# A change to a kernel

A Trainium2 kernel in raw Bass. Each change is traced through the code before it is run; then its result is given, and at the end why.

## The inputs

The reference program's inputs, by name, type and shape:

~~~text
x: float32 [64, 64, 128]
ctx_1024: float32 [64, 64, 128]
mask_Bx1x1xS2_bf1: bool [64, 1, 1, 64]
g_xattn: float32 [2]
g_ffn: float32 [2]
L0_xattn_Wq: float32 [128, 128]
L0_xattn_bq: float32 [128]
L0_xattn_Wqa: float32 [128, 16]
L0_xattn_bqa: float32 [16]
L0_xattn_Wk: float32 [128, 128]
L0_xattn_bk: float32 [128]
L0_xattn_Wka: float32 [128, 16]
L0_xattn_bka: float32 [16]
L0_xattn_Wv: float32 [128, 128]
L0_xattn_bv: float32 [128]
L0_xattn_Wt: float32 [128, 128]
L0_xattn_bt: float32 [128]
L0_xattn_Wp: float32 [128, 128]
L0_xattn_bp: float32 [128]
L0_ffn_W_router: float32 [128, 8]
L0_ffn_b_router: float32 [8]
L0_ffn_W1: float32 [8, 128, 512]
L0_ffn_b1: float32 [8, 512]
L0_ffn_W2: float32 [8, 512, 128]
L0_ffn_b2: float32 [8, 128]
L1_xattn_Wq: float32 [128, 128]
L1_xattn_Wk: float32 [128, 128]
L1_xattn_Wv: float32 [128, 128]
L1_xattn_Wo: float32 [128, 128]
L1_ffn_router_w: float32 [8, 128]
L1_ffn_w1: float32 [8, 128, 512]
L1_ffn_w2: float32 [8, 512, 128]
~~~

## The kernel

This version passes the check below. Parts that the changes do not touch are left out, as marked.

~~~python
from contextlib import ExitStack
import concourse.bass as bass
from concourse import mybir
ALU = mybir.AluOpType
ACT = mybir.ActivationFunctionType
F32 = mybir.dt.float32
F16 = mybir.dt.float16
U32 = mybir.dt.uint32
I32 = mybir.dt.int32
U8 = mybir.dt.uint8
AX = mybir.AxisListType.X
ds = bass.ds
P = 128
D = 128
SEQ = 64
NB = 64
NTOK = NB * SEQ
NT = NTOK // P
CT_TILES = 4
CHUNK = CT_TILES * P
NC = NTOK // CHUNK
NP = NC // 2
CB = CHUNK // SEQ
H, DH = 16, 8
HP = H // 2
HG = 4
E, FF, TOPK = 8, 512, 2
FC = FF // P
SLOTS = NTOK * TOPK
TILE = 256
CAP = NTOK + TILE
ROW16 = 2 * D + 2
TILES = (SLOTS // TILE + E, SLOTS // TILE)
FIX0 = E * CAP
XS_ROWS = E * CAP + E * TILE
DUMMY = SLOTS
Y_ROWS = SLOTS + 2 * E * TILE
WSCALE = 256.0
EPS = 1e-5
BIG = 3.0e38
QK_PARTS = ((0, 1, 0), (0, 0, 1))
QK_ROWS = 3 * HG * DH
QK_SCALE = (float(DH) ** -0.5, 1.0)
MASKED = -60000.0
STORED = 32
XS_LEAD = 8
def bc(ap, axis, n):
# ... lines 48 to 54 stand in the diff
            return ctx.enter_context(nc.sbuf_tensor(name, shape, dt))
        def sem(name):
            return ctx.enter_context(nc.semaphore(name))
        xs = [nc.dram_tensor(f"xs{l}", [XS_ROWS, ROW16], F16).ap() for l in range(2)]
        ys = [nc.dram_tensor(f"ys{l}", [Y_ROWS, D], F32).ap() for l in range(2)]
        qk_dram = [nc.dram_tensor(n, [NC, QK_ROWS, HG, CHUNK], F16).ap() for n in ("q_parts", "k_parts")]
        nmax_dram = nc.dram_tensor("max_rows", [2, HG, HG, HG * CHUNK], F16).ap()
        mask_dram = nc.dram_tensor("mask_row", [NT, P], F16).ap()
        X = sb("X", [P, NT, D])
        XN = sb("XN", [P, NT, D])
        W = sb("W", [P, 11, D])
        wq, wqT, wk, wkT, wv, wtT, wp, wq1T, wk1T, wv1T, wo1T = (W[:, i, :] for i in range(11))
        wa = sb("wa", [P, 2, H])
        wr = sb("wr", [P, 2, E])
        bcol = sb("bcol", [P, 4])
        bacol = sb("bacol", [P, 2])
        bprow = sb("bprow", [1, D])
        brb = sb("brb", [P, E])
# ... lines 73 to 85 left out
        id_tok = sb("id_tok", [P, NT, TOPK], U32)
# ... lines 87 to 99 left out
        oh = sb("oh", [P, TOPK, NT, E])
# ... lines 101 to 106 left out
        wgt = sb("wgt", [P, NT, TOPK])
        adr = sb("adr", [P, TOPK, NT])
        adr_i = sb("adr_i", [P, TOPK, NT], U32)
        pack = sb("pack", [P, 2, CT_TILES, TOPK, ROW16], F16)
# ... lines 111 to 138 left out
        def at(kb, shape, dt=F32):
            size = {F32: 4, U32: 4, F16: 2}[dt]
            n = 1
            for s in shape:
                n *= s
            a = int(kb * 256)
            assert a + n * size // 4 <= WORK // 4, (kb, shape)
            v = work[:, a:a + n * size // 4]
            if dt is not F32:
                v = v.bitcast(dt)
            names = "abcdef"[:len(shape)]
            if len(shape) > 1:
                v = v.rearrange(f"p ({' '.join(names)}) -> p {' '.join(names)}",
                                **{k: s for k, s in zip(names[1:], shape[1:])})
            return v
# ... lines 154 to 164 left out
        wka_bk = at(81, [32])
        wqqa = at(81.25, [32])
        wtp = at(82, [D])
        wqp = at(82.5, [D])
        crow = at(83, [D])
        btq = at(83.5, [2])
        qb = at(83.75, [2])
        kb16 = at(84, [H])
        pq = at(84.25, [NB])
        pkv = at(84.5, [NB])
        smx = at(84.75, [H])
        ssum = at(84.85, [16])
        srec = at(84.95, [16])
        uT = at(85.5, [2, CHUNK])
        w1raw = at(90, [2, FF])
        padt = at(94, [E, 2, ROW16], F16)
        b2b = at(104, [E * D])
        xin = at(0, [XS_LEAD, 2, ROW16], F16)
# ... lines 183 to 189 stand in the diff
        p16 = at(40, [2, 2, 1024], F16)
        q3 = at(32, [2, HG, CHUNK], F16)
        k3 = w2[:, 0:3 * HG * CHUNK // 2].bitcast(F16).rearrange("p (u r n) -> p u r n", u=3, r=HG)
        rmaxq = at(48, [2, CT_TILES, H])
        nmax = at(48.5, [CT_TILES * H])
        nmax16 = at(48.75, [2, CT_TILES * H], F16)
        nmaxT = at(49, [P], F16)
        orec = at(49.25, [32])
        onorm = at(49.5, [2, HP * 2 * DH])
        oT = at(50.5, [2, P])
        v9h = at(68, [2, CT_TILES, H, 2, DH + 1], F16)
        v9l = at(72.5, [2, CT_TILES, H, 2, DH + 1], F16)
        xnT1 = at(40, [2, CHUNK])
        qk16 = w1l[:, 0:8 * CHUNK].rearrange("p (u w h n) -> p u w h n", u=2, w=2, h=2)
        w1raw1 = w2[:, 3 * HG * CHUNK // 2:3 * HG * CHUNK // 2 + 2 * FF].rearrange("p (u n) -> p u n", u=2)
        pexp = XN[:, NT // 2:NT, :].rearrange("p (u t) d -> p u (t d)", u=2)
        PS = ctx.enter_context(nc.psum_tensor("PS", [P, 8, 512], F32))
        PF = PS[:, :, :].rearrange("p b n -> p (b n)")
# ... lines 208 to 210 left out
        x_in = [sem(f"x_in{c}") for c in range(NC)]
        pool_step = sem("pool_step")
        consts = sem("consts")
        dve_step = sem("dve_step")
        fold_ps, fold_sb = sem("fold_ps"), sem("fold_sb")
        xn_done = sem("xn_done")
        xt_ps, xt_done = sem("xt_ps"), sem("xt_done")
        c_ps, c_done = sem("c_ps"), sem("c_done")
        soft = {k: sem(f"soft_{k}") for k in ("logits", "shifted", "exp", "weights", "wT", "blocks", "pooled",
                                              "pooled_sb", "projected", "head_prod")}
        gsem = {k: sem(f"g_{k}") for k in ("moving", "ps", "sb")}
        v_ps, u_done = sem("v_ps"), sem("u_done")
        att_ps, x1_done = sem("att_ps"), sem("x1_done")
        gates = sem("gates")
        fold_in = sem("fold_in")
        rt = [{k: sem(f"r{l}_{k}") for k in ("xn", "xT", "xT_sb", "logits", "lg", "mask", "rank",
                                             "rank_read", "ranked", "count", "packed")} for l in range(2)]
        total, table, gap, gap_exp = (sem(f"r_{k}") for k in ("total", "table", "gap", "exp"))
        scat = [[sem(f"scat{l}_{u}") for u in range(2)] for l in range(2)]
        tails = sem("tails")
        zero, filled = sem("zero"), sem("filled")
# ... lines 232 to 238 stand in the diff
               ("stored", XS_LEAD))}
        rounds = [TILES[l] // XS_LEAD for l in range(2)]
        before = [0, rounds[0]]
        y_in = [sem(f"y_in{u}") for u in range(2)]
        x_ff = [sem(f"x_ff{l}") for l in range(2)]
        xn3, x3t_ps, x3t_sb = sem("xn3"), sem("x3t_ps"), sem("x3t_sb")
        qk_ps, qk_hi, qk_lo = sem("qk_ps"), sem("qk_hi"), sem("qk_lo")
        qk_out = [sem(f"qk_out{u}") for u in range(2)]
        mask_rows, mask_T, mask_sb, mask_out = (sem(f"mask_{k}") for k in ("rows", "T", "sb", "out"))
        blank = sem("blank")
        qk_in = [sem(f"qk_in{u}") for u in range(2)]
        qm_in = [sem(f"qm_in{u}") for u in range(2)]
        q_blank, k_blank = sem("q_blank"), sem("k_blank")
        n_out = sem("n_out")
        n_in = sem("n_in")
        v9_ps, v9_sb, v9_lo = sem("v9_ps"), sem("v9_sb"), sem("v9_lo")
        s_ps, s_max = sem("s_ps"), sem("s_max")
        n_ready, nT_ps, nT_sb = sem("n_ready"), sem("nT_ps"), sem("nT_sb")
        st_ps, p_done, p_hi, p_lo = sem("st_ps"), sem("p_done"), sem("p_hi"), sem("p_lo")
# ... lines 258 to 263 stand in the diff
                engine.wait_ge(s, value)
        def expert_tiles(engine, l, step):
            for q in range(XS_LEAD):
                step(0, q)
            with engine.Fori(1, TILES[l] // XS_LEAD) as i:
                for q in range(XS_LEAD):
                    step(i, q)
        def tiles(c):
            return slice(c * CT_TILES, (c + 1) * CT_TILES)
        def cols(c):
            return slice(c * CHUNK, (c + 1) * CHUNK)
        def pair(p):
            return slice(2 * p * CT_TILES, (2 * p + 2) * CT_TILES)
        def slots(l, c):
            return tiles(c if l == 0 else c % 4)
        NW = 12
        ORDER = [s_.split() for s_ in (
            "load 0/load 1/load 2/load 3/logits 0 0/load 4/weights 0 0/load 5/pool 0 0/split 0/load 6/load 7/heads 0 0/"
            "logits 0 1/split 1/keys 0/weights 0 1/logits 1 0/split 2/pool 0 1/split 3/weights 1 0/heads 0 1/split 4/"
# ... lines 283 to 286 left out
        ORDER = [(s_[0], int(s_[1]), int(s_[-1])) for s_ in ORDER]
# ... lines 288 to 290 left out
        QK_STORES = 6 * 16
# ... lines 292 to 297 left out
        def chunk_at(g, lead):
            k, rest = divmod(g - lead, CT_TILES)
            return k if rest == 0 and 0 <= k < NC else None
# ... lines 301 to 304 left out
        def _(pool):
            n = [0]
            def then(ins):
                n[0] += 1
                ins.then_inc(pool_step, 1)
                pool.wait_ge(pool_step, n[0])
# ... lines 311 to 324 left out
            then(g.memset(hmask[:], 1.0))
# ... lines 326 to 330 left out
            then(g.affine_select(out=hmask[:], in_=hmask[:], compare_op=ALU.is_ge, fill=0.0, base=0,
                                 pattern=[[-DH, H]], channel_multiplier=1))
            g.affine_select(out=hmask[:], in_=hmask[:], compare_op=ALU.is_ge, fill=0.0, base=DH - 1,
                            pattern=[[DH, H]], channel_multiplier=-1)
            g.iota(expert_i[:], [[CAP, E]], base=0, channel_multiplier=0)
            g.iota(rev_i[:], [[-1, E]], base=E, channel_multiplier=0)
            g.iota(id_tok[:], [[TOPK * P, NT], [1, TOPK]], base=0, channel_multiplier=TOPK)
# ... lines 338 to 340 left out
            then(g.iota(eidx_i[:, 1, 0:TILES[1]], [[1, E], [0, TILES[1] // E]], base=0, channel_multiplier=0))
# ... lines 342 to 351 left out
            g.tensor_copy(pid[:, :, :, D:D + 1], id_pad[:, 0:E, :].unsqueeze(3)).then_inc(consts, 1)
            def scatter(l, c, parts=range(CT_TILES)):
                pool.wait_ge(rt[l]["packed"], c + 1)
                pool.wait_ge(rt[l]["ranked"], c // 2 + 1)
                for s in parts:
                    for k in range(TOPK):
                        T = c * CT_TILES + s
                        g.indirect_dma_start(xs[l], bass.IndirectOffsetOnAxis(adr_i[:, k, T:T + 1], 0),
                                             pack[:, c % 2, s, k, :], None).then_inc(scat[l][c % 2], 16)
            def experts(l):
                def step(i, q):
                    pool.wait_ge(ff["yrow"][q % 2], (i + before[l]) * (XS_LEAD // 2) + q // 2 + 1)
                    g.tensor_tensor(turn[:, q:q + 1], lane[0:1, :], lane[0:1, :], ALU.mult).then_inc(ff["turn"][0], 1)
                    for u in range(2):
                        g.indirect_dma_start(
                            ys[l], bass.IndirectOffsetOnAxis(xin[:, q, u, :].bitcast(U32)[:, D:D + 1], 0),
                            yrow[:, q, u, :], None).then_inc(ff["stored"][q], 16)
                expert_tiles(pool, l, step)
# ... lines 370 to 377 stand in the diff
            pool.wait_ge(filled, 16 * (E + 1))
            for step in range(NT + 19):
                if step < NT:
                    pool.wait_ge(p_hi, step + 1)
                    if step >= 2:
                        pool.wait_ge(av_ps, step - 1)
                    g.tensor_tensor(p16[:, step % 2, 1, :], pexp[:, step % 2, :], p16[:, step % 2, 0, :],
                                    ALU.subtract).then_inc(p_lo, 1)
                p_, rest = divmod(step - 19, 2 * CT_TILES)
                if 0 <= p_ < NP:
                    scatter(1, 2 * p_ + rest // CT_TILES, (rest % CT_TILES,))
            pool.wait_ge(table, 2)
            for u in range(2):
                pool.wait_ge(scat[1][u], 16 * CT_TILES * TOPK * (NC // 2))
            for q in range(E - 1):
                g.indirect_dma_start(fixs[:, q, :], None, xs[1][0:FIX0, :],
                                     bass.IndirectOffsetOnAxis(fixadr_i[:, q:q + 1], 0)).then_inc(fix_read, 16)
            experts(1)
        def load_rows(sp, l, i_tile, q):
            for u in range(2):
                r = sp.value_load(rows_i[0:1, ds(i_tile * 2 + u, 1)], min_val=0, max_val=XS_ROWS - P)
                sp.dma_start(xin[:, q, u, :], xs[l][ds(r, P), :]).then_inc(ff["xin"][q], 16)
        def y_rows(l, c):
            return ys[l][c * CHUNK * TOPK:(c + 1) * CHUNK * TOPK, :].rearrange("(s p k) d -> p s (k d)", p=P, k=TOPK)
        x_rows = A["x"].rearrange("(t p) d -> p t d", p=P)
        c_rows = A["ctx"].rearrange("(t p) d -> p t d", p=P)
        out_rows = out.rearrange("(t p) d -> p t d", p=P)
        @block.sync
        def _(sp):
            for c in range(NC):
                t = slice(c * CT_TILES, (c + 1) * CT_TILES)
                sp.dma_start(X[:, t, :], x_rows[:, t, :]).then_inc(x_in[c], 16)
                if c == 0:
                    sp.dma_start(W[:], A["W"].rearrange("w i o -> i w o")).then_inc(w_in, 16)
                    sp.dma_start(wa[:], A["wa"].rearrange("w i o -> i w o")).then_inc(w_in, 16)
                    sp.dma_start(wr[:], A["wr"].rearrange("w i o -> i w o")).then_inc(w_in, 16)
                    sp.dma_start(bcol[:], A["bcol"]).then_inc(w_in, 16)
                    sp.dma_start(bacol[:], A["bacol"]).then_inc(w_in, 16)
                    sp.dma_start(bprow[:], A["bp"]).then_inc(w_in, 16)
                    sp.dma_start(brb[:], A["br"].partition_broadcast(P)).then_inc(w_in, 16)
                    sp.dma_start(b1[:], A["b1"]).then_inc(w_in, 16)
                    sp.dma_start(b2b, A["b2"].partition_broadcast(P)).then_inc(w_in, 16)
                    sp.dma_start(g4[:], A["g"].partition_broadcast(P)).then_inc(w_in, 16)
                    sp.dma_start(mask_u8[:], A["mask"]).then_inc(w_in, 16)
                    sp.dma_start(w2[:].rearrange("p (e c d) -> p e c d", e=E, c=FC),
                                 A["w2_0"].rearrange("e (c p) d -> p e c d", p=P)).then_inc(w_in, 16)
                sp.dma_start(ctx_tok[:, t, :], c_rows[:, t, :]).then_inc(x_in[c], 16)
            sp.wait_ge(zero, 1)
            for e in range(E + 2):
# ... lines 427 to 429 left out
                if e < E:
                    if e >= 2:
                        sp.wait_ge(w1_lo[0], e - 1)
                    sp.dma_start(w1raw[:, e % 2, :], A["w1_0"][e]).then_inc(w1_in[0][e % 2], 16)
            sp.dma_start(nmax_dram.rearrange("t j b n -> (t j b n)").rearrange("(p m n) -> p m n", p=P, m=2),
                         bc(zrow[:, 0:D * 2], 1, 2)).then_inc(filled, 16)
            sp.wait_ge(table, 1)
            sp.wait_ge(consts, 3)
            for e in range(E):
                r = sp.value_load(tail_i[0:1, e:e + 1], min_val=0, max_val=XS_ROWS - TILE)
                sp.dma_start(xs[0][ds(r, TILE), :].rearrange("(u p) n -> p u n", p=P), padt[:, e, :, :]).then_inc(tails, 16)
            sp.wait_ge(tails, 16 * E)
            sp.wait_ge(spare, 16)
            for u in range(2):
                sp.wait_ge(scat[0][u], 16 * CT_TILES * TOPK * (NC // 2))
            def experts(l):
                def step(i, q):
                    wait(sp, ff["stored"][q], (i + before[l]) * STORED)
                    load_rows(sp, l, i * XS_LEAD + q, q)
                expert_tiles(sp, l, step)
# ... lines 450 to 462 stand in the diff
            sp.wait_ge(mask_rows, 1)
            sp.dma_start(mask_dram, mask16[:]).then_inc(mask_out, 16)
            def blocks(dst, which, c, s_):
                for j in range(HG):
                    sp.dma_start(dst[j:QK_ROWS:HG, c % 2, j, :, :], qk_dram[which][c, j:QK_ROWS:HG]).then_inc(s_, 16)
            def load(c):
                u = c % 2
                sp.wait_ge(k_blank, u + 1)
                if c >= 2:
                    sp.wait_ge(s_ps, CT_TILES * (c - 1))
                if c >= 3:
                    sp.wait_ge(st_ps, CT_TILES * (c - 2))
                sp.dma_start(k3[0:QK_ROWS, c % 3, :, :], qk_dram[1][c]).then_inc(qk_in[u], 16)
                sp.dma_start(q3[0:QK_ROWS, u, :, :], qk_dram[0][c]).then_inc(qk_in[u], 16)
                blocks(kmask, 1, c, qk_in[u])
                row = mask_dram[tiles(c), :].rearrange("s p -> (s p)").unsqueeze(0).unsqueeze(1)
                sp.dma_start(kmask[96:97, u, :, :, :].rearrange("o j r n -> o (j r) n"),
                             row.broadcast_to([1, H, CHUNK])).then_inc(qk_in[u], 16)
# ... lines 481 to 493 left out
                    sp.wait_ge(st_ps, CT_TILES * (c - 1))
                sp.wait_ge(n_out, 32 * (c + 1))
                sp.dma_start(qmask[96:104, c % 2, :, :, :].rearrange("p j r n -> p j (r n)"),
                             nmax_dram.rearrange("t j b n -> (t j) b n")).then_inc(n_in, 16)
            def w1_load(e):
                if e >= 2:
                    sp.wait_ge(w1_lo[1], e - 1)
                sp.dma_start(w1raw1[:, e % 2, :], A["w1_1"][e]).then_inc(w1_in[1][e % 2], 16)
            for c in range(NC):
                if c == 0:
                    for ahead in (2, 3, 4, 5):
                        y_load(0, ahead)
                elif c % 2 == 0 and c + 5 < NC:
                    y_load(0, c + 4)
                    y_load(0, c + 5)
                for n, which in enumerate((1, 0)):
                    sp.wait_ge(qk_lo, 2 * c + n + 1)
                    for third, part in enumerate(QK_PARTS[which]):
# ... lines 512 to 523 stand in the diff
                load_blocks(c)
                load_max(c)
                if c + 2 < NC:
                    load(c + 2)
                w1_load(c)
# ... lines 529 to 535 stand in the diff
            sp.wait_ge(fix_kept, 16)
            for u in range(2):
                sp.wait_ge(scat[1][u], 16 * CT_TILES * TOPK * (NC // 2))
# ... lines 539 to 547 stand in the diff
            t = nc.tensor
            def mm(o, lhsT, rhs, start=True, stop=True):
                return t.matmul(o, lhsT, rhs, start=start, stop=stop, skip_group_check=True)
            pe.wait_ge(w_in, 16 * NW)
            pe.wait_ge(consts, 1)
            pe.wait_ge(fold_in, 2)
            mm(PS[:, 4, 0:H], wqT, wa[:, 0, :])
            mm(PS[:, 4, D:2 * D], wtT, wp)
            mm(PS[:, 4, 2 * D:3 * D], wqT, wp)
            mm(PS[0:1, 5, 0:D], btq[:, 0:1], wp)
            mm(PS[:, 5, D:D + 1], wa32[:, 0, :, :].rearrange("p j h -> p (j h)"), bcol[:, 0:1]).then_inc(fold_ps, 1)
            def q_logits(c):
                pe.wait_ge(xt_done, c + 1)
                pe.wait_ge(fold_sb, 1)
                j = 32 * (c % 4)
                mm(PS[j:j + 32, 6 + c // 4, :], wqqa, xnT[:, cols(c)]).then_inc(soft["logits"], 1)
            def load(c):
                pe.wait_ge(xn_done, c + 1)
                if XT_PREV[c] is not None:
                    pe.wait_ge(xt_done, XT_PREV[c] + 1)
                for s in range(CT_TILES):
                    ins = t.transpose(PS[:, XT_BANK[c], s * P:(s + 1) * P], XN[:, c * CT_TILES + s, :], ident[:])
                ins.then_inc(xt_ps, 1)
                pe.wait_ge(x_in[c], 32)
                if CT_PREV[c] is not None:
                    pe.wait_ge(c_done, CT_PREV[c] + 1)
                for s in range(CT_TILES):
                    ins = t.transpose(PS[:, CT_BANK[c], s * P:(s + 1) * P], ctx_tok[:, c * CT_TILES + s, :], ident[:])
                ins.then_inc(c_ps, 1)
                q_logits(c)
# ... lines 578 to 657 left out
            for step, m, n in ORDER:
                if step == "load":
                    load(m)
                elif step == "weights":
                    weights_transposed(m, n)
                elif step == "pool":
                    pool_(m, n)
                elif step == "keys":
                    keys(m)
                elif step == "choose":
                    route_rank(0, m)
                for c in (2 * m, 2 * m + 1):
                    if step == "values":
                        values(c)
                    elif step == "attend":
                        attended(c)
                    elif step == "route":
                        route_transposed(0, c)
                if step == "route":
                    route_logits(0, 2 * m)
                    route_logits(0, 2 * m + 1)
            route_total(0)
            def experts(l):
# ... lines 681 to 687 stand in the diff
                    pe.wait_ge(f["xin"][q], (i + i0) * 32 + 32)
                    wait(pe, f["xT_sb"][v], m)
                    o = PS[:, v, 0:TILE].bitcast(F16).rearrange("p (h u n) -> p h u n", h=2, u=2)
                    for u in range(2):
                        for h in range(2):
                            ins = t.transpose(o[:, h, u, :], xin[:, q, u, h * D:(h + 1) * D], ident16[:])
                    ins.then_inc(f["xT"][v], 1)
                def up(i, q, e):
                    v, m = q % 2, (i + i0) * (XS_LEAD // 2) + q // 2
                    pe.wait_ge(f["xT_sb"][v], m + 1)
                    wait(pe, f["hid"][v], m)
                    for c in range(FC):
                        o = PF[:, (2 + 2 * v) * 512 + c * TILE:(2 + 2 * v) * 512 + (c + 1) * TILE]
                        for k, (w, h) in enumerate(((w1h, 0), (w1h, 1), (w1l, 0))):
                            ins = mm(o, w[:, ds(e * FF + c * P, P)], xgT[:, v, h, :], start=k == 0, stop=k == 2)
                    ins.then_inc(f["up"][v], 1)
                def down(i, q, e):
                    v, m = q % 2, (i + i0) * (XS_LEAD // 2) + q // 2
# ... lines 706 to 712 left out
                def expert(tile):
                    return pe.value_load(eidx_i[0:1, l, ds(tile, 1)], min_val=0, max_val=E - 1)
                def round_(i, first, last):
                    for q in range(XS_LEAD):
                        if q < XS_LEAD - 1:
                            gather(i, q + 1)
                        elif not last:
                            gather(i + 1, 0)
                        up(i, q, expert(i * XS_LEAD + q))
                        if q >= 1:
                            down(i, q - 1, expert(i * XS_LEAD + q - 1))
                        elif not first:
                            down(i - 1, XS_LEAD - 1, expert(i * XS_LEAD - 1))
                n = TILES[l] // XS_LEAD
                gather(0, 0)
                round_(0, True, False)
                with pe.Fori(1, n - 1) as i:
                    round_(i, False, False)
# ... lines 731 to 736 stand in the diff
                pe.wait_ge(xn3, c + 1)
                if c >= 2:
                    pe.wait_ge(x3t_sb, c - 1)
                for s in range(CT_TILES):
                    ins = t.transpose(PS[:, c % 2, s * P:(s + 1) * P], XN[:, c * CT_TILES + s, :], ident[:])
                ins.then_inc(x3t_ps, 1)
                if c >= 2:
                    pe.wait_ge(qk_lo, 2 * (c - 1))
                mm(PS[:, BANK_K[c % 2], :], wk1T, ctT[:, cols(c)]).then_inc(qk_ps, 1)
                pe.wait_ge(x3t_sb, c + 1)
                mm(PS[:, BANK_Q[c % 2], :], wq1T, xnT1[:, c % 2, :]).then_inc(qk_ps, 1)
            def scores(T):
                c, s = T // CT_TILES, T % CT_TILES
                if s == 0:
                    pe.wait_ge(qk_in[c % 2], 16 * QK_LOADS * (c // 2 + 1))
                if T >= 1:
                    pe.wait_ge(s_max, T)
                for b in range(2):
                    q_ = slice(s * P + b * SEQ, s * P + (b + 1) * SEQ)
                    for r in range(HG):
                        ins = mm(PF[b * SEQ:(b + 1) * SEQ, r * 256:(r + 1) * 256], q3[0:97, c % 2, r, q_],
                                 kmask[0:97, c % 2, :, r, q_])
                ins.then_inc(s_ps, 1)
            def scores_by_key(T):
# ... lines 761 to 766 left out
                for b in range(2):
                    q_ = slice(s * P + b * SEQ, s * P + (b + 1) * SEQ)
                    for r in range(HG):
                        ins = mm(PF[b * SEQ:(b + 1) * SEQ, 1024 + r * 256:1024 + (r + 1) * 256],
                                 k3[0:104, c % 3, r, q_], qmask[0:104, c % 2, :, r, q_])
                ins.then_inc(st_ps, 1)
            def weigh(T):
# ... lines 774 to 779 left out
                for hp in range(HP):
                    for k, (h, v) in enumerate(((0, v9h), (0, v9l), (1, v9h))):
# ... lines 782 to 798 left out
            for g in range(G0, G1):
# ... lines 800 to 830 left out
                if k is not None:
                    pe.wait_ge(v9_lo, min(2 * k + 6, NC))
                    route_rank(1, k)
                k = pair_at(g, 15)
                if k is not None:
                    pe.wait_ge(v9_lo, min(2 * k + 5, NC))
# ... lines 837 to 847 left out
        def _(act):
# ... lines 849 to 851 left out
            def load(c):
                act.wait_ge(xt_ps, c + 1)
                a.activation(xnT[:, cols(c)], PS[:, XT_BANK[c], :], ACT.Copy).then_inc(xt_done, 1)
                act.wait_ge(c_ps, c + 1)
                a.activation(ctT[:, cols(c)], PS[:, CT_BANK[c], :], ACT.Copy).then_inc(c_done, 1)
# ... lines 857 to 865 left out
            for step, m, n in ORDER:
                half = slice(n * 512, (n + 1) * 512)
                if step == "load":
                    load(m)
                elif step == "logits":
                    act.wait_ge(soft["shifted"], 2 * m + n + 1)
                    a.activation(se[:, half], sl[:, half], ACT.Exp, scale=float(DH) ** -0.5).then_inc(soft["exp"], 1)
# ... lines 873 to 882 left out
                elif step == "choose":
                    route_exp(0, m)
            def experts(l):
                f, i0 = ff, before[l]
                act.wait_ge(table, l + 1)
                def step(i, q):
                    v, m = q % 2, (i + i0) * (XS_LEAD // 2) + q // 2
                    act.wait_ge(f["up"][v], m + 1)
                    wait(act, f["y"][v], m)
                    b = 2 + 2 * v
                    if l == 0:
                        e = act.value_load(eidx_i[0:1, l, ds(i * XS_LEAD + q, 1)], min_val=0, max_val=E - 1)
                        for c in range(FC):
                            ins = a.activation(hid[:, v, c, :], PF[:, b * 512 + c * TILE:b * 512 + (c + 1) * TILE],
                                               ACT.Relu, bias=b1[:, ds(e * FC + c, 1)], scale=1 / WSCALE)
                    else:
                        ins = a.activation(hid[:, v, :, :].rearrange("p c n -> p (c n)"), banks(b, 1024),
                                           ACT.Gelu, scale=1 / WSCALE)
# ... lines 901 to 906 stand in the diff
                act.wait_ge(x3t_ps, c + 1)
                a.activation(xnT1[:, c % 2, :], PS[:, c % 2, :], ACT.Copy).then_inc(x3t_sb, 1)
                for n, (which, bank) in enumerate(((1, BANK_K), (0, BANK_Q))):
                    act.wait_ge(qk_ps, 2 * c + n + 1)
                    if c >= 2:
                        act.wait_ge(qk_out[c % 2], QK_STORES * (c // 2))
                    a.activation(qk16[:, c % 2, which, 0, :], PS[:, bank[c % 2], :], ACT.Copy, scale=QK_SCALE[which])\
                        .then_inc(qk_hi, 1)
            act.wait_ge(mask_sb, 1)
            for g in range(G0, G1):
                T = g
                if 0 <= T < NT:
                    act.wait_ge(st_ps, T + 1)
                    if T >= 2:
                        act.wait_ge(p_lo, T - 1)
                    a.activation(pexp[:, T % 2, :], banks(2, 1024), ACT.Exp, bias=mask_bias[:, T:T + 1]).then_inc(p_done, 1)
                    act.wait_ge(p_done, T + 1)
                    if T >= 2:
# ... lines 925 to 927 left out
                if 0 <= T < NT:
# ... lines 929 to 931 left out
                    for h2 in range(2):
                        ph = slice(h2 * 64, h2 * 64 + 64)
# ... lines 934 to 941 left out
                        act.wait_ge(n_out, 32 * k)
                    a.activation(nmaxT, PS[:, 7, 0:P // 2].bitcast(F16), ACT.Copy).then_inc(nT_sb, 1)
                k = chunk_at(g, -2)
                if k is not None:
                    act.wait_ge(v9_ps, k + 1)
                    act.wait_ge(blank, 1)
                    if k >= 2:
                        act.wait_ge(av_ps, CT_TILES * (k - 1))
                    for hb in range(2):
                        ph = slice(hb * 64, hb * 64 + 64)
                        ins = a.activation(v9h[ph, k % 2, :, :, hb, 0:DH].rearrange("p s h d -> p (s h) d"),
                                           PS[ph, 7, :].rearrange("p (n d) -> p n d", d=DH), ACT.Copy)
                    ins.then_inc(v9_sb, 1)
                for half in range(2):
                    k = pair_at(g, 15 + half)
                    if k is not None:
                        route_xT(1, 2 * k + half)
                k = pair_at(g, 17)
# ... lines 960 to 965 stand in the diff
            v_ = nc.vector
            def link(ins):
                n[0] += 1
                ins.then_inc(dve_step, 1)
                dve.wait_ge(dve_step, n[0])
            def tt(o, x, y, op):
                return v_.tensor_tensor(o, x, y, op)
            def norm(t, slot, done):
                w = t.stop - t.start
                for T in range(t.start, t.stop):
                    ins = v_.bn_stats(stats[:, T, :], X[:, T, :])
                link(ins)
                for T in range(t.start, t.stop):
                    ins = v_.bn_aggr(mv[:, T, :], stats[:, T, :])
                link(ins)
                x, y, z = nwt[:, 0, 0:w], rstd[:, t], nwt[:, 1, 0:w]
                link(v_.tensor_scalar(x, mv[:, t, 1], EPS, None, ALU.add))
                link(v_.tensor_scalar(z.bitcast(I32), x.bitcast(I32), 1, None, ALU.arith_shift_right))
                link(v_.tensor_scalar(y.bitcast(I32), z.bitcast(I32), -1.0, float(0x5F3759DF), ALU.mult, ALU.add))
                for _ in range(3):
# ... lines 986 to 988 left out
                for s in range(w):
                    T = t.start + s
                    ins = v_.tensor_scalar(XN[:, slot + s, :], X[:, T, :], mv[:, T, 0:1], rstd[:, T:T + 1],
# ... lines 992 to 994 left out
            def split_w1(l, raw, e):
                dve.wait_ge(w1_in[l][e % 2], 16 * (e // 2 + 1))
                o = slice(e * FF, (e + 1) * FF)
# ... lines 998 to 1004 left out
            def load(c):
                dve.wait_ge(x_in[c], 32)
                norm(tiles(c), tiles(c).start, xn_done)
                if c == 0:
                    dve.wait_ge(fold_ps, 1)
                    dve.wait_ge(gates, 1)
                    v_.tensor_copy(wqqa[:, 0:H], PS[:, 4, 0:H])
                    v_.tensor_scalar(wtp, PS[:, 4, D:2 * D], gt[:, 0:1], None, ALU.mult)
                    v_.tensor_scalar(wqp, PS[:, 4, 2 * D:3 * D], gt[:, 0:1], None, ALU.mult)
                    v_.tensor_scalar(wka_bk, wa32[:, 1, 0, :], bcol[:, 1:2], None, ALU.mult)
                    link(tt(crow[0:1, :], PS[0:1, 5, 0:D], bprow[:], ALU.add))
                    v_.tensor_scalar(crow[0:1, :], crow[0:1, :], gt[0:1, 0:1], None, ALU.mult)
                    tt(qb[:, 0:1], PS[:, 5, D:D + 1], bacol[:, 0:1], ALU.add).then_inc(fold_sb, 1)
            def shift(r, a):
                half = slice(a * 512, (a + 1) * 512)
# ... lines 1020 to 1025 left out
                else:
                    dve.wait_ge(soft["logits"], NC + a + 1)
# ... lines 1028 to 1031 left out
            def weights(r, a):
                e3 = se[:, a * 512:(a + 1) * 512].rearrange("p (g l) -> p g l", l=SEQ)
                g_ = slice(a * CB, (a + 1) * CB)
# ... lines 1035 to 1038 left out
            def weight_blocks(r, a):
                dve.wait_ge(soft["wT"], 2 * r + a + 1)
                for hb in range(2):
                    ph = slice(hb * 64, hb * 64 + 64)
                    o = w2blk.rearrange("p (a j s) b h -> p a s j b h", a=2, j=4)[ph, a, :, :, hb, :]
# ... lines 1044 to 1046 left out
            def heads(r, a):
                dst, bias = ((pq, bcol[:, 0:1]), (pkv, bcol[:, 1:2]))[r]
                b_ = slice(a * NB // 2, (a + 1) * NB // 2)
# ... lines 1050 to 1068 left out
            def residual(c):
                dve.wait_ge(att_ps, c + 1)
                x = X[:, tiles(c), :].rearrange("p s d -> p (s d)")
# ... lines 1072 to 1077 left out
            def route_lg(l, c):
                t = tiles(c)
# ... lines 1080 to 1105 left out
            def route_rows(l, p):
# ... lines 1107 to 1113 left out
                link(tt(b2, oh[:, :, t, :], bc(a_, 1, TOPK), ALU.mult))
# ... lines 1115 to 1117 left out
            def route_pack(l, c):
                t, u = tiles(c), c % 2
                if c >= 2:
                    dve.wait_ge(scat[l][u], 16 * CT_TILES * TOPK * (c // 2))
# ... lines 1122 to 1178 left out
            for step, m, a in ORDER:
                if step == "load":
                    load(m)
# ... lines 1182 to 1216 left out
            def experts(l):
                f, i0 = ff, before[l]
# ... lines 1219 to 1224 left out
                def result(i, q):
                    v, m = q % 2, (i + i0) * (XS_LEAD // 2) + q // 2
                    dve.wait_ge(f["y"][v], m + 1)
                    if not (isinstance(i, int) and i + i0 == 0):
                        dve.wait_ge(f["turn"][0], (i + i0 - 1) * XS_LEAD + q + 1)
                        dve.wait_ge(f["stored"][q], (i + i0) * STORED)
# ... lines 1231 to 1234 left out
                    else:
                        ins = v_.tensor_copy(yrow[:, q, :, :], y)
                    ins.then_inc(f["yrow"][v], 1)
                def round_(i, first, last):
                    for q in range(XS_LEAD):
                        if q < XS_LEAD - 1:
                            parts(i, q + 1)
                        elif not last:
                            parts(i + 1, 0)
                        if q >= 1:
                            result(i, q - 1)
                        elif not first:
                            result(i - 1, XS_LEAD - 1)
                rounds_ = TILES[l] // XS_LEAD
                parts(0, 0)
                round_(0, True, False)
                with dve.Fori(1, rounds_ - 1) as i:
                    round_(i, False, False)
# ... lines 1253 to 1269 stand in the diff
            link(v_.tensor_scalar(mask_f[:], mask_f[:], -1.0, None, ALU.add))
            v_.tensor_scalar(mask_f[:], mask_f[:], BIG, None, ALU.mult).then_inc(mask_rows, 1)
            v_.tensor_scalar(wo1T, wo1T, gt[:, 1:2], None, ALU.mult)
            link(v_.memset(cum16[:], 0.0))
# ... lines 1274 to 1289 stand in the diff
            parts_of_projection(NC - 1)
            for g in range(G0, G1):
                T = g - 5
                if 0 <= T < NT:
                    dve.wait_ge(o_ps, T + 1)
                    tt(X[:, T, :], X[:, T, :], PS[:, 6, 0:D], ALU.add).then_inc(x3_done, 1)
                T = g - 3
                if 0 <= T < NT:
                    o = PS[:, 4, 0:HP * 36].rearrange("p (m h b n) -> p m h b n", m=HP, h=2, b=2)
                    rec = orec.rearrange("p (m h b) -> p b m h", b=2, m=HP)
                    dve.wait_ge(av_ps, T + 1)
                    link(v_.reciprocal(orec, PS[:, 4, 0:HP * 36].rearrange("p (k n) -> p k n", n=DH + 1)[:, :, DH]))
                    if T >= 1:
                        dve.wait_ge(oT_ps, T)
                    for b in range(2):
                        ins = tt(onorm[:, b, :].rearrange("p (h m d) -> p m h d", h=2, m=HP), o[:, :, :, b, 0:DH],
                                 bc(rec[:, b, :, :], 3, DH), ALU.mult)
                    ins.then_inc(o_norm, 1)
# ... lines 1308 to 1323 left out
                if k is not None:
                    dve.wait_ge(v9_sb, k + 1)
                    for hb in range(2):
                        ph = slice(hb * 64, hb * 64 + 64)
                        v9 = [v[ph, k % 2, :, :, hb, 0:DH].rearrange("p s h d -> p (s h) d") for v in (v9h, v9l)]
                        ins = tt(v9[1], PS[ph, 7, :].rearrange("p (n d) -> p n d", d=DH), v9[0], ALU.subtract)
# ... lines 1330 to 1350 left out
                if k == 0:
                    for u in range(2):
                        dve.wait_ge(qk_out[u], QK_STORES * NC // 2)
# ... lines 1354 to 1357 left out
            for c in range(NC):
                combine(1, c)
_OUT = ((NB, SEQ, D), "float32")
def kernel(**inputs):
# ... lines 1362 to 1370 left out
    def by_lane(w):
        return w.reshape(D, HG, HG, DH).transpose(0, 1, 3, 2).reshape(D, D)
    wo = v["L1_xattn_Wo"].T.reshape(HP, 2, DH, D).transpose(1, 0, 2, 3).reshape(D, D)
    arrays = {
# ... lines 1375 to 1387 left out
        "w1_0": v["L0_ffn_W1"], "w2_0": v["L0_ffn_W2"], "w1_1": v["L1_ffn_w1"], "w2_1": v["L1_ffn_w2"],
    }
    nc = bacc.Bacc("TRN2", target_bir_lowering=False, num_devices=1)
    A, feed = {}, {}
    for name, a in arrays.items():
        a = np.ascontiguousarray(a)
        feed[f"in_{name}"] = a
        A[name] = nc.dram_tensor(f"in_{name}", a.shape, mybir.dt.from_np(a.dtype), kind="ExternalInput").ap()
    out = nc.dram_tensor("out", (NTOK, D), F32, kind="ExternalOutput").ap()
    build(nc, A, out)
    r = run_bass_kernel_spmd(nc, [feed], core_ids=[0])
    return r.results[0]["out"].reshape(_OUT[0])
~~~

## The check

Each version is built for the chip and then run in the instruction-level simulator with its race detector on. The run must end, and the outputs must be finite and agree with the reference within bounds. A version can fail by a data race, a semaphore race, a deadlock, NaN or inf, wrong values, a read of memory that it has not written, or a refusal by the build. The simulator fills memory that was never written with NaN and refuses most reads of bytes that still belong to an earlier tile.

## Change 1, to the kernel above

~~~diff
--- before.py
+++ after.py
@@ -48,7 +48,7 @@
     shape = list(ap.shape)
     shape.insert(axis, n)
     return ap.unsqueeze(axis).broadcast_to(shape)
-def build(nc, A, out):
+def build(nc, A, out, until=99):
     ctx = ExitStack()
     with ctx:
         def sb(name, shape, dt=F32):
@@ -183,7 +183,7 @@
         xgT = at(8.25, [2, 2, TILE], F16)
         hid = at(10.25, [2, FC, TILE])
         yrow = at(18.5, [XS_LEAD, 2, D])
-        yc = at(44, [2, CT_TILES, TOPK, D])
+        yc = at(44, [4, CT_TILES, TOPK, D])
         fixs = at(104, [7, ROW16], F16)
         qmask = at(0, [2, HG, HG, CHUNK], F16)
         kmask = at(77.5, [2, HG, HG, CHUNK], F16)
@@ -232,7 +232,8 @@
         spare = sem("spare")
         fix_read, fix_kept = sem("fix_read"), sem("fix_kept")
         w1_in = [[sem(f"w1_in{l}_{u}") for u in range(2)] for l in range(2)]
-        w2_in = [sem(f"w2_in{l}") for l in range(2)]
+        w2_in = sem("w2_in")
+        ones_rows = sem("ones_rows")
         w1_lo = [sem(f"w1_lo{l}") for l in range(2)]
         ff = {k: [sem(f"f_{k}{u}") for u in range(n)] for k, n in
               (("xin", XS_LEAD), ("xT", 2), ("xT_sb", 2), ("up", 2), ("hid", 2), ("y", 2), ("yrow", 2), ("turn", 1),
@@ -258,6 +259,11 @@
         av_ps, o_norm = sem("av_ps"), sem("o_norm")
         oT_ps, oT_sb, o_ps, x3_done = sem("oT_ps"), sem("oT_sb"), sem("o_ps"), sem("x3_done")
         stored = sem("stored")
+        YC = (2, 4)
+        def y_slot(l, c):
+            if l == 0:
+                return c % 2, y_in[c % 2], 16 * (c // 2 + 1)
+            return c % 4, ff["xin"][c % 4], 32 * (before[1] + rounds[1]) + 16 * (c // 4 + 1)
         block = ctx.enter_context(nc.Block())
         def wait(engine, s, value):
             if not (isinstance(value, int) and value == 0):
@@ -370,8 +376,14 @@
             for c in range(NC):
                 scatter(0, c)
             experts(0)
+            if until == 2:
+                return
             g.memset(kmask[:, 0, :, :, :], 0.0).then_inc(k_blank, 1)
             pool.wait_ge(x_ff[0], 1)
+            pool.wait_ge(k_blank, 1)
+            then(g.memset(q3[96:97, :, :, :], 1.0))
+            g.memset(k3[96:104, :, :, :], 1.0).then_inc(ones_rows, 1)
+            pool.wait_ge(ones_rows, 1)
             g.memset(qmask[:, 0, :, :, :], 0.0).then_inc(q_blank, 1)
             g.memset(kmask[:, 1, :, :, :], 0.0).then_inc(k_blank, 1)
             g.memset(qmask[:, 1, :, :, :], 0.0).then_inc(q_blank, 1)
@@ -450,13 +462,10 @@
                 for q in range(XS_LEAD):
                     sp.wait_ge(ff["stored"][q], STORED * (before[l] + rounds[l]))
             def y_load(l, c):
-                if c >= 2:
-                    sp.wait_ge(x_ff[l], c - 1)
-                sp.dma_start(yc[:, c % 2, :, :, :].rearrange("p s k d -> p s (k d)"), y_rows(l, c)).then_inc(y_in[c % 2], 16)
-            def store(c):
-                sp.wait_ge(x_ff[1], c + 1)
-                t = slice(c * CT_TILES, (c + 1) * CT_TILES)
-                sp.dma_start(out_rows[:, t, :], X[:, t, :]).then_inc(stored, 16)
+                slot, s_, _ = y_slot(l, c)
+                if c >= YC[l]:
+                    sp.wait_ge(x_ff[l], c - YC[l] + 1)
+                sp.dma_start(yc[:, slot, :, :, :].rearrange("p s k d -> p s (k d)"), y_rows(l, c)).then_inc(s_, 16)
             experts(0)
             y_load(0, 0)
             y_load(0, 1)
@@ -512,12 +521,12 @@
                         rows = qk_dram[which][c, third * 32:(third + 1) * 32]
                         sp.dma_start(rows.rearrange("i r n -> r i n"), qk16[:, c % 2, which, part, :])\
                             .then_inc(qk_out[c % 2], 16)
-                if c in (4, 5):
-                    sp.wait_ge(qk_out[c % 2], QK_STORES * 3)
-                    if c == 4:
-                        sp.wait_ge(blank, 1)
+                if c in (5, 6):
+                    sp.wait_ge(qk_out[(c - 5) % 2], QK_STORES * 3)
+                    if c == 5:
+                        sp.wait_ge(ones_rows, 1)
                         sp.wait_ge(mask_out, 16)
-                    load(c - 4)
+                    load(c - 5)
             for u in range(2):
                 sp.wait_ge(qk_out[u], QK_STORES * NC // 2)
             for c in range(NC):
@@ -529,7 +538,7 @@
             sp.wait_ge(st_ps, NT)
             sp.wait_ge(w1_lo[1], E)
             sp.dma_start(w2[:].rearrange("p (e c d) -> p e c d", e=E, c=FC),
-                         A["w2_1"].rearrange("e (c p) d -> p e c d", p=P)).then_inc(w2_in[1], 16)
+                         A["w2_1"].rearrange("e (c p) d -> p e c d", p=P)).then_inc(w2_in, 16)
             sp.wait_ge(table, 2)
             sp.wait_ge(fix_read, 16 * (E - 1))
             sp.dma_start(xs[1][FIX0:FIX0 + (E - 1) * P, :].rearrange("(q p) n -> p q n", p=P), fixs).then_inc(fix_kept, 16)
@@ -539,9 +548,6 @@
             experts(1)
             for c in range(NC):
                 y_load(1, c)
-                if c >= 1:
-                    store(c - 1)
-            store(NC - 1)
             sp.wait_ge(stored, 16 * NC)
         @block.tensor
         def _(pe):
@@ -681,7 +687,7 @@
                 f, i0 = ff, before[l]
                 pe.wait_ge(w1_lo[l], E)
                 if l == 1:
-                    pe.wait_ge(w2_in[1], 16)
+                    pe.wait_ge(w2_in, 16)
                 pe.wait_ge(table, l + 1)
                 def gather(i, q):
                     v, m = q % 2, (i + i0) * (XS_LEAD // 2) + q // 2
@@ -731,6 +737,8 @@
                 round_(n - 1, False, True)
                 down(n - 1, XS_LEAD - 1, expert(TILES[l] - 1))
             experts(0)
+            if until == 2:
+                return
             pe.wait_ge(mask_rows, 1)
             t.transpose(PS[:, 4, 0:NT], mask_f[:], ident[0:NT, 0:NT]).then_inc(mask_T, 1)
             for c in range(NC):
@@ -901,6 +909,8 @@
                     ins.then_inc(f["hid"][v], 1)
                 expert_tiles(act, l, step)
             experts(0)
+            if until == 2:
+                return
             act.wait_ge(mask_T, 1)
             a.activation(mask_bias[:], PS[:, 4, 0:NT], ACT.Copy).then_inc(mask_sb, 1)
             for c in range(NC):
@@ -960,6 +970,9 @@
                 if k is not None:
                     route_exp(1, k)
             experts(1)
+            for c in range(NC):
+                act.wait_ge(x_ff[1], c + 1)
+                act.dma_start(out_rows[:, tiles(c), :], X[:, tiles(c), :]).then_inc(stored, 16)
         @block.vector
         def _(dve):
             n = [0]
@@ -1253,17 +1266,20 @@
                 round_(rounds_ - 1, False, True)
                 result(rounds_ - 1, XS_LEAD - 1)
             def combine(l, c):
-                dve.wait_ge(y_in[c % 2], 16 * (l * NC // 2 + c // 2 + 1))
+                slot, s_, value = y_slot(l, c)
+                dve.wait_ge(s_, value)
                 for k in range(TOPK):
                     for s in range(CT_TILES):
                         T = c * CT_TILES + s
-                        ins = v_.scalar_tensor_tensor(out=X[:, T, :], in0=yc[:, c % 2, s, k, :],
+                        ins = v_.scalar_tensor_tensor(out=X[:, T, :], in0=yc[:, slot, s, k, :],
                                                       scalar=wgt[:, T, k:k + 1], in1=X[:, T, :],
                                                       op0=ALU.mult, op1=ALU.add)
                     if k == 0:
                         link(ins)
                 ins.then_inc(x_ff[l], 1)
             experts(0)
+            if until == 2:
+                return
             dve.wait_ge(w_in, 16 * NW)
             link(v_.tensor_copy(mask_f[:], mask_u8[:]))
             v_.tensor_scalar(mask16[:], mask_f[:], -1.0, -MASKED, ALU.add, ALU.mult)
@@ -1274,16 +1290,14 @@
             v_.memset(v9l, 0.0)
             link(v_.memset(v9h, 0.0))
             for hb in range(2):
-                v_.memset(v9h[hb * 64:hb * 64 + 64, :, :, :, hb, DH:DH + 1].rearrange("p u s h n -> p (u s h) n"), 1.0)
+                ins = v_.memset(v9h[hb * 64:hb * 64 + 64, :, :, :, hb, DH:DH + 1].rearrange("p u s h n -> p (u s h) n"), 1.0)
+            ins.then_inc(blank, 1)
             for p in range(NP):
                 for c in (2 * p, 2 * p + 1):
                     combine(0, c)
                 dve.wait_ge(x_ff[0], 2 * p + 2)
                 norm(pair(p), pair(p).start, xn3)
-                if p == 0:
-                    v_.memset(q3[96:97, :, :, :], 1.0)
-                    v_.memset(k3[96:104, :, :, :], 1.0).then_inc(blank, 1)
-                else:
+                if p >= 1:
                     parts_of_projection(2 * p - 2)
                     parts_of_projection(2 * p - 1)
             parts_of_projection(NC - 2)
~~~

### Trace

1. The hunks, in order.
- `build(..., until=99)` gains a parameter.
- `yc` at 44 grows from 2 to 4 slots.
- `w2_in` becomes one semaphore and `ones_rows` is new.
- `YC` and `y_slot` are new: layer 1 uses slots `c % 4` and `ff["xin"][c % 4]`.
- Pool takes the memsets of ones in `q3` and `k3`, and gets an `until` return.
- `y_load` uses `y_slot`, and SP's `store` is removed.
- The early `load` moves from c in (4, 5) to (5, 6) and waits on `ones_rows` in place of `blank`.
- The w2 load and its PE wait use the single `w2_in`.
- SP's final loop loses its stores. PE, ACT and DVE get `until` returns.
- ACT issues the output stores.
- `combine` uses `y_slot`. `blank` moves to the last `v9h` memset, and the DVE memsets of ones are gone.

2. `until`: every test is `until == 2`, and the call is `build(nc, A, out)`, so the value is 99. No return is taken.

3. Space of `yc`. A slot is 4·2·128·4 = 4096 bytes, so four slots are 16 KiB, from 44 to 60 KiB; before, 44 to 52. Which tensors lie in 52 to 60? Printed neighbours are `oT` at 50.5, ending at 51.5, and `v9h` at 68. Lines 154 to 164 are left out and may name others. Slots 2 and 3 are used only for l == 1, whose `y_load` follows `experts(1)` on SP. That function ends with `sp.wait_ge(ff["stored"][q], STORED * (before[l] + rounds[l]))` for every q. A stored row follows Pool's turn, DVE's `yrow`, PE's down product and ACT's `hid`, so each engine has passed its attention code. An earlier user of 52 to 60 is therefore finished, as far as printed lines show.

4. Do layer 0 slots stay as they were? `y_slot(0, c)` gives `c % 2`, `y_in[c % 2]`, 16·(c//2+1). For c = 0, 1 no wait; c = 2 waits `x_ff[0]` ≥ 1; c = 7 waits 6. `combine(0, 7)` waits `y_in[1]` ≥ 64, after loads 1, 3, 5, 7. Same numbers as the old formula with l = 0.

5. Layer 1 counts. TILES = (40, 32), so rounds = [5, 4] and before = [0, 5]. Each `xin[q]` receives 2·16 = 32 per round, 9·32 = 288 in all. `y_slot(1, 0)` asks for 304, `y_slot(1, 3)` for 304 on its own semaphore, `y_slot(1, 4)` for 320, `y_slot(1, 7)` for 320. Can 304 be met by something other than the load? Only 288 exist before it, so its 16 are needed. Can loads 0 and 4 be in flight together on one semaphore? Load 4 waits `x_ff[1]` ≥ 4−4+1 = 1, set by `combine(1, 0)`, which has already waited for 304. The Trainium skill's DMA page warns that two DMAs sharing a semaphore can satisfy a wait early; here they never overlap. PE's own waits on `xin` reach 288 at most and are long met. The same `x_ff` wait stops slot 0 from being overwritten while read: load 7 waits 4, after `combine(1, 3)`.

6. Output stores on ACT. `act.wait_ge(x_ff[1], c + 1)` precedes each DMA; DVE raises it on the last instruction of `combine(1, c)`, after both k passes, the first pass linked. Nothing writes those X tiles afterwards. Eight DMAs give 128 to `stored`, and SP waits 16·8 = 128. A DMA issued from ACT is HWDGE, which the Trainium skill's DMA page allows. ACT reaches the loop after `experts(1)`; DVE needs nothing from ACT beyond that, and SP's loads wait only on DVE. No cycle.

7. `w2_in`: the only printed increment is the layer 1 load, 16, and PE waits 16 only if l == 1. The layer 0 load counts on `w_in`. This closes.

8. Pool's ones. `q3` is 32 to 40 KiB; `k3` is the first 3·4·512/2 = 3072 words of `w2`. Could PE still read `w2` in a down product of layer 0? Pool waits `x_ff[0]` ≥ 1, which needs `y_load(0, 0)`, issued after all stored counts of layer 0, hence after all down products. `w1raw1` begins after the `k3` words. SP's `load` writes only `q3[0:QK_ROWS]` and `k3[0:QK_ROWS]` of these two, rows 0 to 95, so rows 96 upwards are disjoint. `xnT1` starts at 40 KiB. A GpSimd memset in SBUF is legal. `then` waits on `pool_step`, and `ones_rows` is waited on by Pool before the qmask memsets. `k_blank` ≥ 1 has one source, the first kmask memset.

9. Who sees the ones before reading? PE's `scores` reads `q3[0:97]` after `qk_in` ≥ 16·QK_LOADS; those increments come from SP's `load`, issued after `sp.wait_ge(ones_rows, 1)` at c = 5. `load(1)` follows on the same queue at c = 6. Pool had incremented `ones_rows` after both memsets. `scores_by_key` has left-out waits, but `qmask` rows 96 to 103 come from `load_max`, which SP issues in the `c` loop after both early loads. All three thirds of `k3` are filled by one memset.

10. The moved early load. At c = 5 SP waits `qk_out[0]` ≥ 96·3 = 288: even chunks 0, 2, 4 are issued, exactly 288. At c = 6 it waits `qk_out[1]` ≥ 288: chunks 1, 3, 5. Both can be met, and as each is the full count issued so far or more than chunk 0 or 1 needs, `qk_dram[...][0]` and `[1]` are complete. Chunk 6 adds to `qk_out[0]`, after its wait. `load(1)` needs `k_blank` ≥ 2, which Pool reaches without SP. `mask_out` is still waited on before `load(0)`. SP does not run the loads at other c, and `load(2)` comes later as before.

11. `blank`. It now fires on the second `v9h` memset of ones (hb = 1). ACT waits `blank` before writing `v9h`. The zero memsets are linked before, and hb = 0 precedes on the strict FIFO of VectorE, so the increment covers both. SP's lost wait on `blank` protected the ones, now covered by `ones_rows`; `v9l` is written later by DVE itself, after `v9_sb`, which ACT raises past `blank`.

12. No fault was found. The riskiest new access is the layer 1 `yc` load into slots 2 and 3 on reused `xin` semaphores; it is closed by the stored waits at the end of `experts` and by the value 304 above the 288 of the rounds. The left-out lines of the work area leave some doubt. The forecast is that the version passes.

Verdict before the run: it passes the check (chance of passing: 88 in 100).

### Result

The version passed the check.

## Why change 1 passed

A near version failed with a data race:

~~~text
RaceCondition: Serialization hazard (Pool instruction with Q7 core 6 writing SBUF partitions 96-111 then Pool instruction with Q7 core 0 writing SBUF partitions 96-111): the earlier instruction is Pool instruction #223 and engine Pool is only synchronized with Pool instructions through #196 when the current instruction issues; two Q7 cores both reading, or both writing, the same 16 SBUF partitions at the same time can corrupt data and hang the Pool engine (seen on trn2 hardware). Make the Pool engine wait for the earlier instruction's completion before it issues the current one.
Earlier instruction:
[cut]
~~~

From that version to this one:

~~~diff
--- before.py
+++ after.py
@@ -381,6 +381,8 @@
             g.memset(kmask[:, 0, :, :, :], 0.0).then_inc(k_blank, 1)
             pool.wait_ge(x_ff[0], 1)
-            g.memset(q3[96:97, :, :, :], 1.0)
+            pool.wait_ge(k_blank, 1)
+            then(g.memset(q3[96:97, :, :, :], 1.0))
             g.memset(k3[96:104, :, :, :], 1.0).then_inc(ones_rows, 1)
+            pool.wait_ge(ones_rows, 1)
             g.memset(qmask[:, 0, :, :, :], 0.0).then_inc(q_blank, 1)
             g.memset(kmask[:, 1, :, :, :], 0.0).then_inc(k_blank, 1)
~~~

The delicate place is Pool's new pair of memsets on a few rows (one row of `q3`, eight of `k3`), which the diff moves over from DVE. `g.memset(kmask[:, 0, :, :, :], 0.0)` starts at partition 0, so core 6 writes partitions 96-111. `g.memset(q3[96:97, :, :, :], 1.0)` starts at 96, so core 0 serves the same 96-111. The two write different bytes, but the rule that decides, stated by the message, goes by partitions: two cores must not both write the same 16 at once. The Trainium skill's GPSIMD page agrees that consecutive Pool instructions are no barrier between the cores.

In the near version only `pool.wait_ge(x_ff[0], 1)` stood between them, which waits for DVE's combine and not for the memset. The message (core 6 writing, then core 0, Pool synchronized only through #196) fits this pair, so #223 is likely the `kmask` memset; the message does not name the buffers.

Here `pool.wait_ge(k_blank, 1)` holds `q3` until that memset completes. The reverse turn, `k3[96:104]` by core 0 and then `qmask[:, 0]` with core 6 on 96-111, is closed by `pool.wait_ge(ones_rows, 1)`; its failure alone was not run. `q3` and `k3` both start at 96 and both fall to core 0, so the `then` is not what this rule needs.

On a chip. No chip run of this version is shown, and a pass in the simulator leaves that open.

The trace in hindsight. The forecast was right, but the reasons missed the risk the near version exposes. Step 8 noted the `k_blank` and `ones_rows` waits and took them as counts; it never mapped start partitions to Q7 cores, which is what makes them necessary. Step 12 accordingly named the layer 1 load as riskiest.

Step 10 is false where it says `k_blank` ≥ 2 is one "which Pool reaches without SP": Pool first does `pool.wait_ge(x_ff[0], 1)`, which step 8 itself ties to `y_load(0, 0)`, an SP load. That load is issued earlier, so no cycle follows.

The recounts 288, 304, 320 and 128 hold. Step 3 rested partly on left-out work-area lines, and step 9 on left-out waits; the result reports no fault from either in the simulator.

To carry over. When memsets on a few rows move to Pool, work out from each operand's start partition which Q7 core serves each 16 partitions, and check that a Pool wait or an explicit drain covers the completion of an earlier instruction in which another core also writes the same partitions, even where the bytes differ.
